# A change to a kernel

A Trainium2 kernel in raw Bass. Each change is traced through the code before it is run; then its result is given, and at the end why.

## The inputs

From the reference program:

~~~python
kernel_name = 'mk_flamingo_gated_d1_seqx_r2_8d81c7'
~~~

The reference program's inputs, by name, type and shape:

~~~text
x: float32 [8, 512, 512]
ctx_1024: float32 [8, 512, 512]
mask_BxS2_ik0: int32 [8, 512]
g_xattn: float32 [1]
g_ffn: float32 [1]
L0_xattn_gamma: float32 [512]
L0_xattn_ctx_gamma: float32 [512]
L0_xattn_Wq: float32 [512, 1024]
L0_xattn_Wkv: float32 [512, 128]
L0_xattn_Wout: float32 [1024, 512]
L0_xattn_Wff1: float32 [512, 4096]
L0_xattn_Wff2: float32 [2048, 512]
L0_ffn_slot_query: float32 [1, 16, 512]
L0_ffn_d_Wq: float32 [512, 512]
L0_ffn_d_Wk: float32 [512, 512]
L0_ffn_d_Wv: float32 [512, 512]
L0_ffn_d_Wo: float32 [512, 512]
L0_ffn_d_bq: float32 [512]
L0_ffn_d_bk: float32 [512]
L0_ffn_d_bv: float32 [512]
L0_ffn_d_bo: float32 [512]
L0_ffn_c_Wq: float32 [512, 512]
L0_ffn_c_Wk: float32 [512, 512]
L0_ffn_c_Wv: float32 [512, 512]
L0_ffn_c_Wo: float32 [512, 512]
L0_ffn_c_bq: float32 [512]
L0_ffn_c_bk: float32 [512]
L0_ffn_c_bv: float32 [512]
L0_ffn_c_bo: float32 [512]
L0_ffn_e_ln_g: float32 [16, 512]
L0_ffn_e_ln_b: float32 [16, 512]
L0_ffn_e_W1: float32 [16, 512, 2048]
L0_ffn_e_b1: float32 [16, 2048]
L0_ffn_e_Wg: float32 [16, 512, 2048]
L0_ffn_e_bg: float32 [16, 2048]
L0_ffn_e_W2: float32 [16, 2048, 512]
L0_ffn_e_b2: float32 [16, 512]
~~~

## The kernel

This version passes the check below. Parts that the changes do not touch are left out, as marked.

~~~python
import concourse.bass as bass
from concourse import mybir
from contextlib import ExitStack
F32 = mybir.dt.float32
F32R = mybir.dt.float32r
I32 = mybir.dt.int32
ALU = mybir.AluOpType
ACT = mybir.ActivationFunctionType
AX = mybir.AxisListType
P = 128
B, S, D = 8, 512, 512
KT = D // P
TT = S // P
H, DH = 16, 64
HP = H // 2
FF = 2048
NS, E = 16, 16
# ... lines 18 to 23 stand in the diff
def products(hi_lo_w, hi_lo_m):
    (w_hi, w_lo), (m_hi, m_lo) = hi_lo_w, hi_lo_m
    return ((w_hi, m_hi), (w_hi, m_lo), (w_lo, m_hi))
class Memory:
    def __init__(self, nc, stage, whole, taken=None):
        self.nc, self.stage, self.whole, self.taken = nc, stage, whole, taken
    def sbuf(self, name, shape, dtype=F32):
        return self.stage.enter_context(self.nc.sbuf_tensor(name, shape, dtype))
    def bank(self, name):
        return self.stage.enter_context(self.nc.psum_tensor(name, [P, 512], F32))
    def sem(self, name):
        if self.taken is None:
            return self.whole.enter_context(self.nc.semaphore(name))
        self.taken.append(self.nc.alloc_semaphore(name=name))
        return self.taken[-1]
def rows_mean_var(nc, stats, mean, var, half):
    col = lambda i: stats[:, :, i:i + 1].rearrange("p n o -> p (n o)")
    v = nc.vector
    v.tensor_tensor(half, col(1), col(4), ALU.subtract)
    v.tensor_tensor(mean, col(1), col(4), ALU.add)
    v.tensor_tensor(var, col(2), col(5), ALU.add)
    v.drain()
    v.tensor_scalar(mean, mean, 0.5, None, ALU.mult)
    v.tensor_scalar(half, half, 0.5, None, ALU.mult)
    v.tensor_scalar(var, var, 1.0 / D, None, ALU.mult)
    v.drain()
    v.tensor_tensor(half, half, half, ALU.mult)
    v.drain()
    v.tensor_tensor(var, var, half, ALU.add)
    v.drain()
def load_piece(sp, place, xnT_d, pair, i, arrival):
    k, tok = i // TT, slice(i % TT * P, (i % TT + 1) * P)
    for part, t in enumerate(place):
        for j in range(2):
            sp.dma_start(plain(t[:, 2 * j:2 * j + 2, :]), xnT_d[part, 2 * pair + j, :, k::2, tok]).then_inc(arrival, 16)
# ... lines 59 to 84 left out
def several_blocks(nc, whole, taken, I, ident, gates, x1_d, x1_out_of_first, x1_stores):
    with ExitStack() as stage:
        mem = Memory(nc, stage, whole, taken)
# ... lines 88 to 93 left out
        wq = mem.sbuf("all_wq", [P, KT, H * DH])
        wkv = mem.sbuf("all_wkv", [P, KT, 3 * DH])
        wo = mem.sbuf("all_wo", [P, HP, D])
        gam = mem.sbuf("all_gam", [P, 2, KT])
        ones, bias = mem.sbuf("all_ones", [1, P]), mem.sbuf("all_bias", [1, S])
# ... lines 99 to 104 left out
        nT = mem.sbuf("all_nT", [P, 2, KT, S])
        kk = mem.sbuf("all_k", [P, S])
        val = mem.sbuf("all_v", [P, TT, 2, DH])
        mem.sbuf("all_around_first_weights", [P, 4 * 1024])
        qT = mem.sbuf("all_q", [P, HP, S])
        prob, pT = mem.sbuf("all_prob", [P, S]), mem.sbuf("all_pT", [P, S])
        top, total = mem.sbuf("all_top", [P, 1]), mem.sbuf("all_total", [P, 1])
        acc = mem.sbuf("all_acc", [P, HP, S])
# ... lines 113 to 124 left out
        half = [slice(0, DH), slice(DH, P)]
# ... lines 126 to 130 left out
        def sync(sp):
# ... lines 132 to 134 left out
            sp.dma_start(wkv[:, :, 0:DH], wkv_v[:, :, 0:DH]).then_inc(weights_in, 16)
            sp.dma_start(wkv[:, :, DH:3 * DH], wkv_v).then_inc(weights_in, 16)
# ... lines 137 to 148 left out
        def tensor(pe):
            begin(pe)
            pe.wait_ge(weights_in, 96)
            with pe.Fori(0, B) as b:
# ... lines 153 to 162 left out
                for j in range(TT):
                    for k in range(KT):
                        last = nc.tensor.matmul(bank[1][:, j * DH:(j + 1) * DH], nT[:, 0, k, j * P:(j + 1) * P], wkv[:, k, P:P + DH],
# ... lines 166 to 173 left out
                for n, (i, odd, t) in enumerate(turns):
# ... lines 175 to 178 left out
                    nc.tensor.matmul(bank[0][:, :], ones[:, :], bias[:, :], start=False, stop=True).then_inc(pe_step, 1)
# ... lines 180 to 193 left out
        def scalar(act):
            begin(act)
            act.wait_ge(weights_in, 96)
            with act.Fori(0, B) as b:
# ... lines 198 to 206 left out
                for i in range(HP):
                    last = nc.scalar.activation(qT[:, i, :], bank[i][:, :], ACT.Copy, scale=DH ** -0.5)
# ... lines 209 to 212 left out
        def vector(dve):
            begin(dve)
            nc.vector.memset(ones[:, :], 1.0)
            dve.wait_ge(weights_in, 96)
            with dve.Fori(0, B) as b:
# ... lines 218 to 234 left out
                for odd in range(2):
                    last = nc.vector.tensor_copy(val[:, :, odd, :], bank[1][:, 0:TT * DH].rearrange("p (j v) -> p j v", j=TT))
# ... lines 237 to 240 left out
                        nc.vector.tensor_reduce(top[:, :], bank[0][:, :], AX.X, ALU.max)
                        nc.vector.drain()
                        nc.vector.tensor_scalar(top[:, :], top[:, :], -1.0, None, ALU.mult).then_inc(dve_step, 1)
                        after(dve, act_step, A + block * 2 + (3 + odd + 1))
                        nc.vector.tensor_reduce(total[:, :], prob[:, :], AX.X, ALU.add)
                        nc.vector.drain()
                        nc.vector.reciprocal(total[:, :], total[:, :])
                        nc.vector.drain()
                        nc.vector.tensor_scalar(prob[:, :], prob[:, :], total[:, 0:1], None, ALU.mult).then_inc(dve_step, 1)
                        after(dve, pe_step, T + block * 6 + (3 + 3 * odd + 2))
                        nc.vector.tensor_copy(pT[:, :], bank[1][:, :]).then_inc(dve_step, 1)
                        after(dve, pe_step, T + block * 6 + (3 + 3 * odd + 3))
                        nc.vector.tensor_copy(acc_blocks[half[odd], bass.ds(block, 1), :].rearrange("p o q -> p (o q)"), bank[2][half[odd], 0:P]).then_inc(dve_step, 1)
                after(dve, pe_step, T + PE_N)
                for t in range(TT):
                    last = nc.vector.scalar_tensor_tensor(x_rows[:, t, :], bank[4 + t][:, :], gates[:, 0:1], x_rows[:, t, :], ALU.mult, ALU.add)
                last.then_inc(dve_step, 1)
    return SeveralBlocks(sync, tensor, scalar, vector)
def cross_attention(nc, whole, taken, I, ident, gates, many, first, x1_d, xnT_d, t_d, PIECES):
    x1_out = whole.enter_context(nc.semaphore("x1_out"))
    several_steps = several_blocks(nc, whole, taken, I, ident, gates, x1_d, x1_out, B * (TT * 16))
    with ExitStack() as stage:
        mem = Memory(nc, stage, whole, taken)
        pair_bank = lambda name: stage.enter_context(nc.psum_tensor(name, [P, 2, 512], F32))
        x_v = I["x"].rearrange("b (t p) d -> b p t d", p=P)
        x1_v = x1_d.rearrange("b (t p) d -> b p t d", p=P)
        mask = I["mask_BxS2_ik0"]
        wq_hi = mem.sbuf("wq_hi", [P, KT, H * DH], F32R)
        wq_lo = mem.sbuf("wq_lo", [P, KT, H * DH], F32R)
        wkv_hi = mem.sbuf("wkv_hi", [P, KT, 3 * DH], F32R)
        wkv_lo = mem.sbuf("wkv_lo", [P, KT, 3 * DH], F32R)
        wo_hi = mem.sbuf("wo_hi", [P, HP, D], F32R)
        wo_lo = mem.sbuf("wo_lo", [P, HP, D], F32R)
        gam = mem.sbuf("gam", [P, 2, KT])
        minus = mem.sbuf("minus", [P, P], F32R)
        first_bias = mem.sbuf("first_bias", [P, B])
        start = mem.sbuf("start", [1, B], I32)
        ones = mem.sbuf("att_ones", [1, P])
        live, dead = mem.sbuf("live", [P, P]), mem.sbuf("dead", [P, P])
        mask_i = live[:, :].bitcast(I32)
        inv_count, k_sum = (mem.sbuf(n, [P, 1]) for n in ("inv_count", "k_sum"))
        ROWS = TT + 1
        stats = mem.sbuf("stats", [P, ROWS, 6])
# ... lines 284 to 289 stand in the diff
        nT_lo = mem.sbuf("nT_lo", [P, KT, S], F32R)
        cT_hi = mem.sbuf("cT_hi", [P, KT, P], F32R)
        cT_lo = mem.sbuf("cT_lo", [P, KT, P], F32R)
        k_hi = [mem.sbuf(f"k_hi{i}", [P, P], F32R) for i in range(2)]
        k_lo = [mem.sbuf(f"k_lo{i}", [P, P], F32R) for i in range(2)]
        v_hi = [mem.sbuf(f"v_hi{i}", [P, 3 * DH], F32R) for i in range(2)]
        v_lo = [mem.sbuf(f"v_lo{i}", [P, 3 * DH], F32R) for i in range(2)]
# ... lines 297 to 304 stand in the diff
        prob_lo = mem.sbuf("prob_lo", [P, 2, S], F32R)
        inv = mem.sbuf("inv", [P, 2, S])
        acc = mem.sbuf("acc", [P, 2, S])
        oT_hi = mem.sbuf("oT_hi", [P, HP, S], F32R)
        oT_lo = mem.sbuf("oT_lo", [P, HP, S], F32R)
        x_rows = mem.sbuf("x_rows", [P, TT, D])
        piece_place = [mem.sbuf(f"piece_{n}", [P, 4, P], F32R) for n in ("sum", "high")]
        SC, MX, OB = (pair_bank(n) for n in ("att_scores", "att_maxima", "att_out"))
        G = [mem.bank(f"att_general{i}") for i in range(2)]
        two = lambda ap: ap.rearrange("p i s -> p (i s)")
        raw_wkv = inv[:, 0, :].rearrange("p (k n) -> p k n", k=KT)
        raw_wq = [two(x_rows[:, 0:2, :]), two(x_rows[:, 2:4, :]), two(prob[:, :, :]), two(acc[:, :, :])]
        raw_wo = raw_wq[0:2]
        wo_pairs = lambda t, j: two(t[:, 2 * j:2 * j + 2, :])
        bias_rows = dead[0:B * TT, 0:P]
        mask_rows = live[0:B * TT, 0:P].bitcast(I32)
        small = x_rows[0:1, 0, :]
        live_col = inv[0:B * TT, 1, 0:1]
        key_bias = inv[:, 1, 32:32 + B * TT]
        flag_place = inv[0:1, 1, 64:64 + 6 * B * TT]
        live_f, rank, from_end, is_first = (flag_place[:, i * B * TT:(i + 1) * B * TT].rearrange("o (b j) -> o b j", j=TT) for i in range(4))
        best, begin, several = (flag_place[:, 4 * B * TT + i * B:4 * B * TT + (i + 1) * B] for i in range(3))
        flat = lambda ap: ap.rearrange("o b j -> o (b j)")
        first_in = [mem.sem(f"first_in{t}") for t in range(2)]
        x_in, c_in, mask_in, masks_in = (mem.sem(n) for n in ("x_in", "c_in", "mask_in", "masks_in"))
        gam_in, gates_in, wkv_in = (mem.sem(n) for n in ("gam_in", "gates_in", "wkv_in"))
        wq_in = [mem.sem(f"wq_in{k}") for k in range(KT)]
        wo_in = [mem.sem(f"wo_in{k}") for k in range(2)]
        xres_in, xnT_out = mem.sem("xres_in"), mem.sem("xnT_out")
        ident_ready, consts, bias_ready, flags_turned, firsts_ready, firsts_spread, start_ready = (
            mem.sem(n) for n in ("ident_ready", "consts", "bias_ready", "flags_turned", "firsts_ready", "firsts_spread", "start_ready"))
        wq_hi_done, wq_lo_pool, wq_lo_dve, wkv_done, wo_done = (mem.sem(n) for n in ("wq_hi_done", "wq_lo_pool", "wq_lo_dve", "wkv_done", "wo_done"))
        var_ready, rstd_ready, c_normed, x_normed = (mem.sem(n) for n in ("var_ready", "rstd_ready", "c_normed", "x_normed"))
        g_ready, g_free = mem.sem("g_ready"), mem.sem("g_free")
        x_hi_done, c_hi_done, q_hi_done, keys_ready = (mem.sem(n) for n in ("x_hi_done", "c_hi_done", "q_hi_done", "keys_ready"))
        max_scores, max_taken, m_turned, m_heads_ready = (mem.sem(n) for n in ("max_scores", "max_taken", "m_turned", "m_heads_ready"))
        scores, hi_probs, probs, low_probs, heads_out, inv_ready, heads_taken, o_done, out_ready, x_added = (
            mem.sem(n) for n in ("scores", "hi_probs", "probs", "low_probs", "heads_out", "inv_ready", "heads_taken", "o_done", "out_ready", "x_added"))
        many_ready = mem.sem("many_ready")
        piece_in, piece_made, piece_out = (mem.sem(f"piece_{n}") for n in ("in", "made", "out"))
        pieces_of = lambda b: [2 * b - 2, 2 * b - 1] if 1 <= b <= PIECES // 2 else []
        q_scale = DH ** -0.5
        halves = [slice(0, DH), slice(DH, P)]
        order = [("x", 0, k) for k in range(KT)]
        order += [("q", 0, 0), ("q", 0, 1), ("q", 0, 2), ("c", 0, 0), ("q", 0, 3), ("kv", 0, 0)] + [("q", 0, i) for i in range(4, HP)]
        order += [("x", 1, k) for k in range(KT)] + [("c", 1, 0), ("kv", 1, 0)]
        for b in range(B - 1):
            order += [("q", b + 1, i) for i in range(HP)]
            if b + 2 < B:
                order += [("x", b + 2, k) for k in range(KT)] + [("c", b + 2, 0), ("kv", b + 2, 0)]
        use = {what: n for n, what in enumerate(order)}
        bank_of = lambda *what: (SC, MX)[what[2] // 2][:, what[2] % 2, :] if what[:2] == ("x", 0) else G[use[what] % 2]
        turned = lambda *what: use[what] + 1
        late = B - 2
        def out_banks(b):
            return [G[0][:, :], G[1][:, :], MX[:, 0, :], MX[:, 1, :]] if b >= late else [SC[:, 0, :], SC[:, 1, :], MX[:, 0, :], MX[:, 1, :]]
        rows_of = lambda n: slice(0, ROWS) if n > 4 else slice(1, ROWS) if n % 2 else slice(0, 1)
        max_bank = lambda b, i: SC if b == 0 and i % 2 else MX
        with nc.Block() as block:
            @block.sync
            def _(sp):
# ... lines 366 to 394 left out
                for b in range(B):
                    firsts.append(sp.value_load(start[0:1, b:b + 1], min_val=0, max_val=S - P))
# ... lines 397 to 440 left out
            def _(pe):
# ... lines 442 to 465 left out
                def keys_values(b):
# ... lines 467 to 476 left out
                    for k in range(KT):
                        for c, w in products((cT_hi, cT_lo), (wkv_hi, wkv_lo)):
                            last = nc.tensor.matmul(bank[:, P:P + DH], c[:, k, :], w[:, k, P:P + DH], start=n == 0, stop=n == 3 * KT - 1)
# ... lines 480 to 513 left out
                def turn_maxima(b):
# ... lines 515 to 517 left out
                    for t in range(TT):
                        last = nc.tensor.transpose(OB[0:MC, 0, t * P:(t + 1) * P], m_rows[:, t, :], ident[:, :])
                    last.then_inc(m_turned, 1)
                def pair_scores(b, i):
# ... lines 522 to 531 left out
                    for half, odd in zip(halves, range(2)):
                        at = odd * DH + i
                        last = nc.tensor.matmul(SC[:, odd, :], minus[half, at:at + 1].to_broadcast([DH, P]), m_heads[half, :], start=False, stop=True)
                    last.then_inc(scores, 1)
                def pair_out(b, i):
                    hi, lo = v_hi[b % 2], v_lo[b % 2]
                    cols = [slice(DH, 3 * DH), slice(0, P)]
                    pe.wait_ge(hi_probs, b * HP + i + 1)
                    if b or i:
                        pe.wait_ge(heads_taken, b * HP + i)
                    for odd in range(2):
                        nc.tensor.matmul(OB[:, odd, :], hi[:, cols[odd]], prob_hi[:, odd, :], start=True, stop=False)
                        nc.tensor.matmul(OB[:, odd, :], lo[:, cols[odd]], prob_hi[:, odd, :], start=False, stop=False)
                    pe.wait_ge(low_probs, b * HP + i + 1)
                    for odd in range(2):
                        last = nc.tensor.matmul(OB[:, odd, :], hi[:, cols[odd]], prob_lo[:, odd, :], start=False, stop=True)
                    last.then_inc(heads_out, 1)
                def output(b, i, tiles=range(TT)):
                    pe.wait_ge(o_done, b * HP + i + 1)
                    banks = out_banks(b)
                    for t in tiles:
                        if i == 0 and b > late:
                            pe.wait_ge(x_added, late * TT + t + 1)
                        if i == 0 and t == 0 and b == late:
                            pe.wait_ge(g_free, len(order))
                        if i == 0 and t == 0 and b < late:
                            pe.wait_ge(probs, (b + 1) * HP)
                        if i == 0 and t == 2 and b <= late:
                            pe.wait_ge(max_taken, (b + 2) * HP)
                        for n, (o, w) in enumerate(products((oT_hi, oT_lo), (wo_hi, wo_lo))):
                            last = nc.tensor.matmul(banks[t], o[:, i, t * P:(t + 1) * P], w[:, i, :],
                                                    start=i == 0 and n == 0, stop=i == HP - 1 and n == 2)
                        if i == HP - 1:
                            last.then_inc(out_ready, 1)
                def last_outputs(b):
                    pe.wait_ge(o_done, (b + 1) * HP)
                    for t in range(TT):
                        output(b, HP - 2, [t])
                        output(b, HP - 1, [t])
                pe.wait_ge(ident_ready, 1)
                pe.wait_ge(bias_ready, 1)
                nc.tensor.transpose(OB[:, 0, 0:B * TT], bias_rows, ident[0:B * TT, 0:B * TT])
                nc.tensor.matmul(OB[0:1, 1, 0:B * TT], live_col, ident[0:B * TT, 0:B * TT], start=True, stop=True).then_inc(flags_turned, 1)
                turn_first()
                pe.wait_ge(firsts_ready, 1)
                nc.tensor.matmul(OB[:, 1, 0:B * TT], ones[:, :], flat(is_first), start=True, stop=True).then_inc(firsts_spread, 1)
                for i in range(3):
                    queries(0, i)
                turn_context(0)
                queries(0, 3)
                keys_values(0)
                for i in range(4, HP):
                    queries(0, i)
                    if i < HP - 1:
                        maxima(0, 2 * i - 8)
                        maxima(0, 2 * i - 7)
                turn_x(1, 0)
                maxima(0, HP - 2)
                turn_x(1, 1)
                maxima(0, HP - 1)
                turn_x(1, 2)
                turn_x(1, 3)
                turn_context(1)
                turn_maxima(0)
                keys_values(1)
                for b in range(B):
                    for i in range(HP):
                        pair_scores(b, i)
                        if b + 1 < B:
                            queries(b + 1, i)
                            if i:
                                maxima(b + 1, i - 1)
                        elif i + 1 < HP:
                            output(late, i + 1)
                        else:
                            output(b, 0)
                            output(b, 1)
                        pair_out(b, i)
                    if b + 1 < B:
                        maxima(b + 1, HP - 1)
                    if b == late:
                        output(b, 0)
                        turn_maxima(b + 1)
                    elif b + 1 == B:
# ... lines 616 to 638 left out
            def _(act):
# ... lines 640 to 663 left out
                def logarithms(b, i):
# ... lines 665 to 667 left out
                    for odd in range(2):
                        nc.scalar.activation(inv[halves[odd], i % 2, :], OB[halves[1 - odd], odd, :], ACT.Ln)
                def inverses(b, i):
                    act.drain()
                    nc.scalar.activation(inv[:, i % 2, :], inv[:, i % 2, :], ACT.Exp, scale=-1.0).then_inc(inv_ready, 1)
# ... lines 673 to 730 left out
            def _(pool):
# ... lines 732 to 735 left out
                nc.gpsimd.memset(plain(m_heads[:, :]), 0.0).then_inc(consts, 1)
                nc.gpsimd.memset(m_rows[:, :, :], 0.0).then_inc(consts, 1)
# ... lines 738 to 786 left out
            def _(dve):
# ... lines 788 to 825 left out
                def keys_values(b):
                    dve.wait_ge(g_ready, turned("kv", b, 0))
                    bank, par = bank_of("kv", b, 0), b % 2
                    mid = slice(DH, P)
                    nc.vector.tensor_copy(k_hi[par][:, :], bank[:, 0:P])
                    nc.vector.tensor_copy(v_hi[par][:, mid], bank[:, P:P + DH])
                    nc.vector.drain()
                    nc.vector.tensor_tensor(k_max[:, :], plain(k_hi[par][:, :]), live[:, :], ALU.mult)
                    nc.vector.tensor_tensor(k_lo[par][:, :], bank[:, 0:P], plain(k_hi[par][:, :]), ALU.subtract)
                    nc.vector.tensor_tensor(v_lo[par][:, mid], bank[:, P:P + DH], plain(v_hi[par][:, mid]), ALU.subtract).then_inc(g_free, 1)
                    nc.vector.drain()
                    nc.vector.tensor_reduce(k_sum[:, :], plain(k_max[:, :]), AX.X, ALU.add)
                    nc.vector.drain()
                    nc.vector.tensor_tensor(k_sum[:, :], k_sum[:, :], inv_count[:, :], ALU.mult)
                    nc.vector.drain()
                    nc.vector.scalar_tensor_tensor(k_max[:, :], dead[:, :], k_sum[:, 0:1], plain(k_max[:, :]), ALU.mult, ALU.add).then_inc(keys_ready, 1)
                    nc.vector.drain()
                def low_queries(b, i):
                    dve.wait_ge(q_hi_done, b * HP + i + 1)
                    nc.vector.scalar_tensor_tensor(q_lo[:, i, :], bank_of("q", b, i)[:, :], q_scale, plain(q_hi[:, i, :]),
                                                   ALU.mult, ALU.subtract).then_inc(g_free, 1)
                def maxima(b, i):
                    dve.wait_ge(max_scores, b * HP + i + 1)
                    tops = m_rows[:, :, i:i + DH + 1:DH].rearrange("p t o -> p o t")
                    nc.vector.tensor_reduce(tops, max_bank(b, i)[:, :, :].rearrange("p o (t k) -> p o t k", t=TT), AX.X, ALU.max).then_inc(max_taken, 1)
                def maxima_by_head(b):
                    dve.wait_ge(m_turned, b + 1)
                    nc.vector.tensor_copy(m_heads[0:MC, :], OB[0:MC, 0, :]).then_inc(m_heads_ready, 1)
                def low_probs_of(b, i):
                    dve.wait_ge(probs, b * HP + i + 1)
                    nc.vector.tensor_tensor(two(prob_lo[:, :, :]), two(prob[:, :, :]), two(plain(prob_hi[:, :, :])), ALU.subtract).then_inc(low_probs, 1)
                def normalise(b, i):
                    dve.wait_ge(inv_ready, b * HP + i + 1)
                    if b * HP + i >= 2:
                        dve.wait_ge(o_done, b * HP + i - 1)
                    for half, odd in zip(halves, range(2)):
                        last = nc.vector.tensor_tensor(acc[half, i % 2, :], OB[half, odd, :], inv[half, i % 2, :], ALU.mult)
                    last.then_inc(heads_taken, 1)
                def add_rows(b, tiles):
                    dve.wait_ge(xres_in, (b + 1) * (TT * 16))
                    for t in tiles:
                        dve.wait_ge(out_ready, b * TT + t + 1)
                        nc.vector.scalar_tensor_tensor(x_rows[:, t, :], out_banks(b)[t], gates[:, 0:1], x_rows[:, t, :],
                                                       ALU.mult, ALU.add).then_inc(x_added, 1)
                nc.vector.memset(ones[:, :], 1.0)
                def split_wq(k):
                    dve.wait_ge(wq_hi_done, k + 1)
                    nc.vector.tensor_tensor(wq_lo[:, k, :], raw_wq[k], plain(wq_hi[:, k, :]), ALU.subtract).then_inc(wq_lo_dve, 1)
                dve.wait_ge(masks_in, 16)
                nc.vector.tensor_scalar(bias_rows, mask_rows, 0.0, MASKED, ALU.is_equal, ALU.mult)
                for j in range(TT):
                    nc.vector.memset(from_end[:, :, j:j + 1], float(TT - j))
                nc.vector.drain()
                nc.vector.tensor_reduce(live_col, bias_rows, AX.X, ALU.max).then_inc(bias_ready, 1)
                dve.wait_ge(ident_ready, 1)
                nc.vector.tensor_scalar(minus[:, :], ident[:, :], -1.0, None, ALU.mult)
                dve.wait_ge(flags_turned, 1)
                nc.vector.tensor_copy(key_bias, OB[:, 0, 0:B * TT])
                nc.vector.tensor_scalar(flat(live_f), OB[0:1, 1, 0:B * TT], MASKED / 2, None, ALU.is_ge)
                nc.vector.drain()
                nc.vector.tensor_tensor(rank, live_f, from_end, ALU.mult)
                nc.vector.drain()
                nc.vector.tensor_scalar(rank[:, :, TT - 1:TT], rank[:, :, TT - 1:TT], 0.5, None, ALU.max)
                nc.vector.drain()
                nc.vector.tensor_reduce(best, rank, AX.X, ALU.max)
                nc.vector.drain()
                nc.vector.tensor_tensor(is_first, rank, best.unsqueeze(2).to_broadcast([1, B, TT]), ALU.is_equal).then_inc(firsts_ready, 1)
                nc.vector.tensor_scalar(begin, best, 1.0, None, ALU.max)
                nc.vector.drain()
                nc.vector.tensor_scalar(begin, begin, float(-P), float(S), ALU.mult, ALU.add)
                nc.vector.tensor_tensor(rank, live_f, is_first, ALU.subtract)
                nc.vector.drain()
                nc.vector.tensor_copy(start[:, :], begin).then_inc(start_ready, 1)
                nc.vector.tensor_reduce(several, rank, AX.X, ALU.max)
                row_stats(0, range(1, ROWS))
                variances(range(1, ROWS))
                dve.wait_ge(rstd_ready, 1)
                for t in range(TT):
                    nc.vector.tensor_scalar(xin[:, t, :], xin[:, t, :], mean(1 + t), rstd[:, 1 + t:2 + t], ALU.subtract, ALU.mult).then_inc(x_normed, 1)
                dve.wait_ge(gam_in, 32)
                split_wq(0)
                low_x(0, 0)
# ... lines 908 to 916 left out
                places = [(slice(0, DH), slice(0, DH)), (slice(DH, 3 * DH), slice(0, P))]
# ... lines 918 to 929 left out
                dve.wait_ge(firsts_spread, 1)
                spread_first = OB[:, 1, 0:B * TT]
# ... lines 932 to 1005 left out
class FirstGroup:
    def __init__(self, nc, whole, plan, I, xnT_d):
        self.nc, self.I, self.xnT_d = nc, I, xnT_d
        self.raw, self.w1, (self.b12, self.b11, self.b21), self.a21 = plan
        self.b12_in = whole.enter_context(nc.semaphore("ff_first_b12_in"))
        self.raw_in, self.a_hi, self.first_lo, *self.factor_in = (whole.enter_context(nc.semaphore(f"ff_first_{n}")) for n in ("raw_in", "a_hi", "a_lo", "b11_in", "b21_in"))
# ... lines 1012 to 1031 left out
def feed_forward(nc, whole, taken, I, gates, early, turned_place, x_stats, load_slot, x1_begun, x1_d, xnT_d, t_d, made_pieces):
    with ExitStack() as stage:
        mem = Memory(nc, stage, whole)
# ... lines 1035 to 1047 left out
        for name in ("b22", "t2", "t1", "b12", "b11", "b21", "t3", "t4"):
            slots[name] = mem.sbuf(f"ff_{name}", [P, 2, 2, S], F32R)
        factor = [slots[n] for n in ("b11", "b21", "t2", "t1", "b22", "t3", "t4")]
        first, second, gate0, gate1 = ([mem.sbuf(f"ff_{n}{i}", [P, S]) for i in range(2)] for n in ("first", "second", "gate0", "gate1"))
        u = [mem.sbuf(f"u{i}", [P, 2, 2, S], F32R) for i in range(4)]
# ... lines 1053 to 1084 left out
        flat = lambda t: t.rearrange("p k s -> p (k s)")
# ... lines 1086 to 1413 left out
        def gpsimd(pool):
# ... lines 1415 to 1427 left out
            def low_w1(f):
                raw, (hi, lo) = raw_of(f), [w1_of(f)[:, part] for part in range(2)]
                flat = lambda t: t.rearrange("p i n -> p (i n)")
                if f >= PLAIN:
                    pool.wait_ge(a_hi, a_hi_count(f))
                    tt(flat(lo[:, 0:2, :]), raw[:, 0, :], flat(plain(hi[:, 0:2, :])), ALU.subtract)
# ... lines 1434 to 1436 left out
                tt(flat(lo[:, 2:6, :]), s_sums[:, :], flat(plain(hi[:, 2:6, :])), ALU.subtract).then_inc(w1_lo, 1)
# ... lines 1438 to 1582 left out
    sbuf = lambda name, shape: stack.enter_context(nc.sbuf_tensor(name, shape, F32))
# ... lines 1584 to 1586 left out
    sbuf("to_slot_vectors", [P, 3 * KT * FF + 18 * 256 + 576])
    vectors = {f"{n}_col": sbuf(f"d_b{n}_col", [P, KT]) for n in "kq"}
    vectors["sq"] = sbuf("sq", [NS, D])
    return w, xin, vectors
def load_slot_vectors(sp, I, vectors, small_in):
    sp.dma_start(vectors["sq"][:, :], I["L0_ffn_slot_query"].rearrange("o s d -> (o s) d")).then_inc(small_in, 16)
    for n in "kq":
        sp.dma_start(vectors[f"{n}_col"][:, :], I[f"L0_ffn_d_b{n}"].rearrange("(k p) -> p k", p=P), allow_slow_non_contiguous=True).then_inc(small_in, 16)
class SlotSteps:
    def __init__(self, second_rows, turn_weights, make_queries, make_products, turn_first_rows, first_copies, first_statistics, keep_queries, keep_products, keep_first_rows):
        self.second_rows = second_rows
        self.turn_weights, self.make_queries, self.make_products, self.turn_first_rows = turn_weights, make_queries, make_products, turn_first_rows
        self.first_copies, self.first_statistics = first_copies, first_statistics
        self.keep_queries, self.keep_products, self.keep_first_rows = keep_queries, keep_products, keep_first_rows
def slot_attention(nc, whole, I, ident, x_stats, slot_w, weights_in, wo_in, xin, x_in, vectors, small_in, ff, x1_stored, ff_down, low_bytes, o2T, hT, x1_d, yT_d):
    with ExitStack() as stage:
        mem = Memory(nc, stage, whole)
        x_v = x1_d.rearrange("b (t p) d -> b p t d", p=P)
        CH = P // SD
        with ExitStack() as after_prelude:
            over = Memory(nc, after_prelude, whole)
            over.sbuf("values_out_weights_place", [P, 2, KT, D])
            over.sbuf("second_w1_first_part", [P, D])
            e_gain, e_shift, h_in, o1 = (over.sbuf(n, [P, D]) for n in ("e_gain", "e_shift", "h_in", "o1"))
            oT = over.sbuf("oT_s", [P, KT, P])
            b2 = over.sbuf("e_b2_rows", [E, D])
            bo_rows = over.sbuf("bo_rows", [P, D])
        with ExitStack() as plan:
            plan.enter_context(nc.sbuf_tensor("to_second_w1", [P, (low_bytes - 4 * KT * FF) // 4 - B * TT * 6], F32))
            second_w1 = plan.enter_context(nc.sbuf_tensor("e_w1_1", [P, KT, FF], F32))
        bias_rows = [second_w1[32 * n:32 * n + E, KT - 1, :] for n in range(2)]
        mem.sbuf("slot_weights_place", [P, 4, KT, D])
        every = mem.sbuf("every", [NS, P])
        mean, var, rstd, half = (mem.sbuf(f"y_{n}", [P, B * TT]) for n in ("mean", "var", "rstd", "half"))
        columns = mem.sbuf("slot_columns", [P, 32])
# ... lines 1622 to 1628 stand in the diff
            pass
        A = [mem.sbuf(f"A_{part}", [P, KT, HS], F32R) for part in ("hi", "lo")]
        wkT = mem.sbuf("wkT", [P, KT, D])
        y = mem.sbuf("y", [P, TT, D])
        mem.sbuf("y_xin_place", [P, TT, D])
        with nc.sbuf_tensor("e_wg_0", [P, KT, FF], F32) as first_wg:
            pass
        yn = [mem.sbuf(f"yn_{part}", [P, 2, TT, D], F32R) for part in ("hi", "lo")]
        with nc.sbuf_tensor("e_w2_0", [P, FF // P, D], F32) as first_w2:
            pass
        yT = [mem.sbuf(f"yT_{part}", [P, KT, S], F32R) for part in ("hi", "lo")]
        pT = [second_pT, [mem.sbuf(f"pT_{part}_odd", [P, TT, HS], F32R) for part in ("hi", "lo")]]
        prob = mem.sbuf("d_prob", [P, 2, S])
        z = mem.sbuf("z", [P, 2, D])
        with nc.sbuf_tensor("e_wg_1", [P, KT, FF], F32) as second_wg:
            pass
        zT = mem.sbuf("zT", [P, KT, SH, B, NS])
        with nc.sbuf_tensor("e_w2_1", [P, FF // P, D], F32) as second_w2:
            pass
        wq, wk, wv, wo = (slot_w[n] for n in "qkvo")
        sq, bk_col, bq_col = (vectors[n] for n in ("sq", "k_col", "q_col"))
        down_ready, down_taken, all_tiles = ff_down
        mem.sbuf("vectors_place", [P, 18 * 256 + 576 + D + 2 * 8])
        own_rows = mem.sbuf("own_rows", [P, CH])
        sqT = mem.sbuf("sqT", [P, KT, NS])
        qT = mem.sbuf("qT", [P, KT, NS])
        q_diag = mem.sbuf("q_diag", [P, KT, CH, NS])
        G = [mem.bank(f"slot_general{i}") for i in range(6)]
        SC = [mem.bank(f"slot_scores{i}") for i in range(2)]
        w1_in, wg_in, w2_in = ([mem.sem(f"e_{n}_in{i}") for i in range(2)] for n in ("w1", "wg", "w2"))
        gains_in, bias_in = mem.sem("d_gains_in"), mem.sem("e_bias_in")
        y_ready, yn_hi_done, yn_lo_done, *yT_out = (mem.sem(f"d_{n}") for n in ("y_ready", "yn_hi", "yn_lo", "yT_hi_out", "yT_lo_out"))
        g_ready, g_hi, g_free = (mem.sem(f"d_{n}") for n in ("g_ready", "g_hi", "g_free"))
        scored, nb_ready, exps = (mem.sem(f"d_{n}") for n in ("scored", "nb_ready", "exps"))
        built, copied, kept = (mem.sem(f"d_{n}") for n in ("built_by_pe", "copied_by_act", "kept_by_dve"))
# ... lines 1664 to 1684 left out
        flat = lambda t, i: t[:, 2 * i:2 * i + 2, :].rearrange("p t n -> p (t n)")
# ... lines 1686 to 1900 left out
        def scalar(act):
            def probs(b):
                for i in range(2):
                    act.wait_ge(g_ready, done("p", b, i))
                    nc.scalar.copy(flat(pT[b % 2][0], i), bank_of("p", b, i)[:, :]).then_inc(g_hi, 1)
# ... lines 1906 to 1984 left out
        def vector(dve):
            def prob_lows(b):
                for i in range(2):
                    dve.wait_ge(g_hi, split_done["p", b, i])
                    nc.vector.tensor_tensor(flat(pT[b % 2][1], i), bank_of("p", b, i)[:, :], plain(flat(pT[b % 2][0], i)), ALU.subtract).then_inc(g_free, 1)
# ... lines 1990 to 1997 left out
            def inverse(b):
                dve.wait_ge(exps, (b + 1) * 2)
                nc.vector.reciprocal(inv[b % 2], total)
                nc.vector.drain()
            def sums(b, i):
                dve.wait_ge(g_ready, done("z", b, i))
                nc.vector.tensor_scalar(z[:, i, :], bank_of("z", b, i)[:, :], inv[b % 2][:, i:i + 1], None, ALU.mult).then_inc(g_free, 1)
# ... lines 2005 to 2090 left out
def experts(nc, whole, I, ident, hT, o2T, early_w, w1_in, wg_in, w2_in, bias_rows, bias_in):
    with ExitStack() as stage:
        mem = Memory(nc, stage, whole)
# ... lines 2094 to 2330 left out
def token_attention(nc, whole, I, ident, gates, low_bytes, early_weights, o2T, bo_place, x1_d, yT_d, out):
    lent, wo, wqT, bias, wk_in, wv_in, wo_in, c_small_in = early_weights
    wk, wv = (lent[:, i, :, :] for i in (1, 2))
    with ExitStack() as stage:
        mem = Memory(nc, stage, whole)
# ... lines 2336 to 2339 left out
        PB = TT // 2
        HALF = P // 2
        bias_k = mem.sbuf("bias_k", [P, B, HS])
        top, total = (mem.sbuf(f"c_{n}", [P, PB, 2 * SH]) for n in ("top", "total"))
        kT = mem.sbuf("c_kT", [P, KT, P])
        v_biased = mem.sbuf("v_biased", [P, KT, P])
        used = 4 * (B * HS + 4 * PB * SH + 2 * KT * P)
        mem.sbuf("c_filler", [P, (low_bytes - 4 * KT * FF - used) // 4])
# ... lines 2348 to 2350 left out
        yT = [[mem.sbuf(f"c_yT_{part}0", [P, KT, S], F32R) for part in ("hi", "lo")]]
# ... lines 2352 to 2361 left out
        yT.append([mem.sbuf(f"c_yT_{part}1", [P, KT, S], F32R) for part in ("hi", "lo")])
# ... lines 2363 to 2369 left out
        SC = [mem.bank(f"c_scores{i}") for i in range(PB)]
        TB = [mem.bank(f"c_turned{i}") for i in range(PB)]
        OB = [mem.bank(f"c_out{i}") for i in range(TT)]
# ... lines 2373 to 2378 left out
        spare, every_bank = [*TB, *OB], [*TB, *OB, *SC]
# ... lines 2380 to 2406 left out
        with nc.Block() as block:
# ... lines 2408 to 2442 left out
            def _(pe):
# ... lines 2444 to 2497 left out
                def sums(b):
# ... lines 2499 to 2503 left out
                    for t in range(TT):
# ... lines 2505 to 2507 left out
                        for r in range(HT):
                            for a, w in products([p[:, j, t % 2, r, :] for p in values_of(b)], [w[:, b, r, :] for w in VW]):
                                last = nc.tensor.matmul(OB[t][:, :], a, w, start=n == 0, stop=n == 3 * HT - 1)
# ... lines 2511 to 2613 left out
            def _(dve):
# ... lines 2615 to 2635 left out
                def low_parts(b):
                    for j in range(PB):
                        dve.wait_ge(p_hi, b * PB + j + 1)
                        flat = [p[:, j].rearrange("p t r n -> p (t r n)") for p in values_of(b)]
                        nc.vector.tensor_tensor(flat[1], turned_bank(b, j)[:, :], plain(flat[0]), ALU.subtract).then_inc(p_lo, 1)
                def add_to_x(b):
                    dve.wait_ge(x_in[b % 2], arrived(b, 16))
                    for t in range(TT):
                        dve.wait_ge(summed, b * TT + t + 1)
                        nc.vector.scalar_tensor_tensor(xs[b % 2][:, t, :], OB[t][:, :], gates[:, 1:2], xs[b % 2][:, t, :], ALU.mult, ALU.add).then_inc(x_done, 1)
# ... lines 2646 to 2668 left out
                for k in range(KT):
                    for g in range(CH):
                        keys_low(k, g)
                dve.wait_ge(w_ready, made("v"))
                nc.vector.tensor_tensor(v_biased[:, :, :], of_bank("v")[:, :].rearrange("p (k n) -> p k n", k=KT),
                                        bias["v"][:, :].unsqueeze(2).to_broadcast([P, KT, P]), ALU.add).then_inc(w_free, 1)
                dve.wait_ge(w_hi, hi_done["bo",])
                nc.vector.tensor_tensor(bo_rows[SD:HALF], bo[SD:HALF], plain(bo_rows[SD:HALF]), ALU.subtract).then_inc(w_free, 1)
                shift(0)
                for b in range(2):
                    values_low(b)
                normalise(0)
                for b in range(2, 4):
                    values_low(b)
                shift(1)
                for b in range(4, B):
                    values_low(b)
                for b in range(B - 2):
                    low_parts(b)
                    normalise(b + 1)
                    shift(b + 2)
                    if b == B - 3:
                        normalise(B - 1)
                        low_parts(B - 2)
                    add_to_x(b)
                low_parts(B - 1)
                add_to_x(B - 2)
                add_to_x(B - 1)
def gated_block(nc, I, out):
    scratch = lambda name, shape: nc.dram_tensor(name, shape, F32, kind="Internal").ap()
    x1_d = scratch("x1", [B, S, D])
    xnT_d = scratch("xnT", [2, B, P, KT, S])
    t_d = scratch("ff_t_factors", [B // 2, 4, P, 2, 2, S])
    made_pieces = 12
    with ExitStack() as whole:
# ... lines 2704 to 2709 stand in the diff
            first_raw = sbuf(plan, "ff_first_raw", [P, 2, KT * P])
            sbuf(plan, "ff_first_stats_place", [P, B * TT * 6])
            first_w1 = reserved(plan, "ff_first_w1", [P, 2, 7, HK])
            sbuf(plan, "ff_first_other_places", [P, 2 * 2 * 7 * HK + 3 * KT * S])
            first_b = [reserved(plan, f"ff_first_b{n}", [P, 2, 2, S]) for n in ("12", "11", "21")]
            sbuf(plan, "ff_first_sums_place", [P, 2 * KT * S + 8 * S + 3 * KT * S])
            first_a21 = reserved(plan, "ff_first_a21", [P, 2, 2, HK])
        with ExitStack() as plan:
            turned_place = [plan.enter_context(nc.sbuf_tensor(f"ff_t_{n}", [P, 4, P], F32R)) for n in ("sum", "high")]
        first = FirstGroup(nc, whole, (first_raw, first_w1, first_b, first_a21), I, xnT_d)
        taken = []
        x1_begun = cross_attention(nc, whole, taken, I, ident, gates, many, first, x1_d, xnT_d, t_d, made_pieces)
        with nc.sbuf_tensor("bo_place", [P, D], F32R) as bo_place:
            pass
        o2T = sbuf(whole, "o2T", [P, KT, P])
        with ExitStack() as until_experts:
            hT = sbuf(until_experts, "hT", [P, KT, E, B])
            with ExitStack() as until_slots:
                x_stats = sbuf(until_slots, "x_stats", [P, B * TT, 6])
                slot_w_in, slot_wo_in, slot_x_in, slot_small_in = (whole.enter_context(nc.semaphore(f"slot_{n}_in")) for n in ("weights", "wo", "x", "small"))
                with ExitStack() as place:
                    slot_w, slot_x, slot_vectors = slot_places(nc, place, expert_low_bytes())
                def load_slot(sp, what):
                    if what == "rows":
                        load_slot_vectors(sp, I, slot_vectors, slot_small_in)
                        sp.dma_start(slot_x[:, :, :], x1_d.rearrange("b (t p) d -> b p t d", p=P)[0]).then_inc(slot_x_in, 16)
                    else:
                        for w in what:
                            sp.dma_start(slot_w[w][:, :, :], I[f"L0_ffn_d_W{w}"].rearrange("(k p) n -> p k n", p=P)).then_inc(slot_wo_in if w in "vo" else slot_w_in, 16)
                ff, x1_stored, ff_down = feed_forward(nc, whole, taken, I, gates, first, turned_place, x_stats, load_slot, x1_begun, x1_d, xnT_d, t_d, made_pieces)
                early_w, w1_in, wg_in, w2_in, bias_rows, bias_in = slot_attention(nc, whole, I, ident, x_stats, slot_w, slot_w_in, slot_wo_in, slot_x, slot_x_in, slot_vectors, slot_small_in,
                                                              ff, x1_stored, ff_down, expert_low_bytes(), o2T, hT, x1_d, xnT_d)
            early_weights = experts(nc, whole, I, ident, hT, o2T, early_w, w1_in, wg_in, w2_in, bias_rows, bias_in)
        token_attention(nc, whole, I, ident, gates, 4 * KT * E * B + expert_low_bytes(), early_weights, o2T, bo_place, x1_d, xnT_d, out)
INPUTS = ["x", "ctx_1024", "mask_BxS2_ik0", "g_xattn", "g_ffn"] + [f"L0_xattn_{n}" for n in (
# ... lines 2745 to 2747 left out
def kernel(**inputs):
# ... lines 2749 to 2757 left out
    out = nc.dram_tensor("out", [B, S, D], F32, kind="ExternalOutput").ap()
    gated_block(nc, I, out)
    return run_bass_kernel_spmd(nc, [arrays], core_ids=[0]).results[0]["out"]
~~~

## The check

Each version is built for the chip and then run in the instruction-level simulator with its race detector on. The run must end, and the outputs must be finite and agree with the reference within bounds. A version can fail by a data race, a semaphore race, a deadlock, NaN or inf, wrong values, a read of memory that it has not written, or a refusal by the build. The simulator fills memory that was never written with NaN and refuses most reads of bytes that still belong to an earlier tile.

## Change 1, to the kernel above

~~~diff
--- before.py
+++ after.py
@@ -18,6 +18,7 @@
 SH, SD = 16, 32
 HS = SH * NS
 EPS = 1e-5
+LINE = 256
 MASKED = -1e30
 def plain(ap):
     return ap.bitcast(F32)
@@ -284,6 +285,9 @@
         mv = mem.sbuf("mean_var", [P, ROWS, 2])
         spread, rstd = (mem.sbuf(n, [P, ROWS]) for n in ("spread", "rstd"))
         mean = lambda n: mv[:, n, 0:1]
+        MC = DH + HP
+        m_rows = mem.sbuf("m_rows", [P, TT, MC])
+        mem.sbuf("att_to_next_line", [P, 224 // 4])
         xin = mem.sbuf("xin", [P, TT, D])
         craw = mem.sbuf("craw", [P, D])
         nT_hi = mem.sbuf("nT_hi", [P, KT, S], F32R)
@@ -297,8 +301,6 @@
         k_max = mem.sbuf("k_max", [P, P], F32R)
         q_hi = mem.sbuf("q_hi", [P, HP, S], F32R)
         q_lo = mem.sbuf("q_lo", [P, HP, S], F32R)
-        MC = DH + HP
-        m_rows = mem.sbuf("m_rows", [P, TT, MC])
         m_heads = mem.sbuf("m_heads", [P, S], F32R)
         prob = mem.sbuf("prob", [P, 2, S])
         prob_hi = mem.sbuf("prob_hi", [P, 2, S], F32R)
@@ -1622,7 +1624,8 @@
         shift, top, nb, total, mv, *inv = (columns[:, 2 * i:2 * i + 2] for i in (0, 1, 2, 3, 5, 4, 10))
         last_rstd, spare_col = columns[:, 22:23], columns[:, 30:31]
         sd, bv_col, stat1 = columns[:, 12:13], columns[:, 16:16 + KT], columns[:, 24:30]
-        used = 4 * (B * TT * 6 + 4 * KT * D + P + 4 * B * TT + 32)
+        mem.sbuf("slot_to_next_line", [P, LINE // 2 // 4])
+        used = 4 * (B * TT * 6 + 4 * KT * D + P + 4 * B * TT + 32) + LINE // 2
         second_pT = [mem.sbuf(f"pT_{part}_even", [P, TT, HS], F32R) for part in ("hi", "lo")]
         mem.sbuf("slot_filler", [P, (low_bytes - used) // 4 - 2 * TT * HS])
         with nc.sbuf_tensor("e_w1_0", [P, KT, FF], F32) as first_w1:
@@ -2704,6 +2707,7 @@
         sbuf = lambda stack, name, shape: stack.enter_context(nc.sbuf_tensor(name, shape, F32))
         ident, gates = sbuf(whole, "ident", [P, P]), sbuf(whole, "gates", [P, 2])
         many = whole.enter_context(nc.sbuf_tensor("many", [1, 1], I32))
+        sbuf(whole, "to_next_line", [P, LINE // 4 // 4])
         reserved = lambda plan, name, shape: plan.enter_context(nc.sbuf_tensor(name, shape, F32R))
         HK = KT // 2 * P
         with ExitStack() as plan:
~~~

### Trace

1. The hunks in order.
 - `LINE = 256` is a new constant.
 - In `cross_attention`, `MC` and `m_rows` move ahead of `xin`, followed by a 224-byte pad `att_to_next_line`.
 - The old `MC`/`m_rows` lines after `q_lo` go.
 - In `slot_attention`, a 128-byte pad precedes `second_pT`, and `used` grows by 128.
 - In `gated_block`, a 64-byte pad `to_next_line` follows `many`.
 - No semaphore, PSUM bank, wait or operand shape changes.

2. Names. `MC = DH + HP` is 72, and both terms are module constants. The printed users of `m_rows` are the PE transpose in `turn_maxima`, the Pool memset and `maxima`, all inside the later block, so the name exists. `m_rows` is `[128, 4, 72]`, 1152 bytes, as before. `LINE` is defined at module level before both functions run. The pads are never accessed, so no unwritten byte is read through them.

3. Slot arithmetic. The new pad holds `256 // 2 // 4` = 32 floats, 128 bytes. `used` gains 128, so `slot_filler` loses 32 floats. The place after it, `first_w1`, therefore keeps its offset. Only `second_pT` moves, by 128 bytes. The separate plan `to_second_w1` counts from the stage start and neither gains nor loses. `used` appears in the filler expression after its update, so the sum stays consistent.

4. The whole-kernel pad has `256 // 4 // 4` = 16 floats, 64 bytes. It comes before `first_raw`, `turned_place`, `bo_place` and every stage, so plans and real tiles shift equally. Does any address reservation count from zero? The printed ones are relative allocations on the same stack; `low_bytes` is measured from the base of `x_stats`, just below the slot stage. That closes for the printed lines.

5. Space in `cross_attention`, in bytes, with each tile rounded to 32.
 - Whole: 512+32+32+64 = 640.
 - Weights through `wo_lo`: 71680.
 - Small tiles from `gam` to `rstd`: 2464.
 - `m_rows` plus pad: 1376.
 - `xin` through `q_lo`: 69120.
 - `m_heads` through the pieces: 67584.
 - Total: 640+71680+2464+1376+69120+67584 = 212864.

 The Trainium skill gives 224 KiB less 16 KiB of descriptor scratch, 212992. The margin is 128 bytes. The growth is 288 from 212576. Any builder constants would need to fit in those 128 bytes; the printed lines do not show them. The pads land `xin` on a 256-byte line exactly if 128 bytes precede `ident`, which would make the total exactly 212992. It fits, with no slack.

6. Now the overlap with `FirstGroup`, whose places are planned over the attention stage. From the stage base:
 - raw 0..4096, then 768 of stats;
 - `first_w1` 4864..19200, filler to 72448;
 - b12 72448..80640, b11 to 88832, b21 to 97024;
 - filler to 154368, a21 to 158464.

 Old `m_rows` sat at 143264..144416, in filler. New `m_rows` sits at 74144..75296, inside b12.

7. Question: can b12 arrive while `m_rows` is live? `m_rows` is written by `tops` reductions for each pair and last read by `turn_maxima(7)`, issued at the end of trip b=6, signalled by `m_turned`. The old residents of b12 include `live`, `dead`, statistics and `xin`. Keys of batch 7 are made one trip earlier, in b=5. A load gated only on those would meet the later maxima of batch 7. A load gated on the final queries or later reads would come close to, or after, the maxima turn. The loading lines and their waits are left out, so the order cannot be settled here. It remains a possible race.

8. The other early places. b11 formerly lay over `xin`, `craw` and `nT_hi`, and still does. b21 lay over `nT_hi` and `nT_lo`, and still does. a21 covered the tail of `prob_hi` and most of `prob_lo`; with a 224-byte shift it covers the same two. `first_w1` stays over the query weights, which do not move. No new neighbour enters those.

9. `m_rows` contents. Pool zeroes all 72 columns, then DVE writes columns `i` and `i+64`; PE transposes all of `m_rows[:, t, :]`. Unwritten columns keep Pool's zero provided nothing else lands there before the last turn, which is step 7's condition again. Operands keep fp32 and SBUF placement; the tile's start is 32-byte aligned and each operand starts a whole number of floats into it, so the skill's element-alignment rule holds.

10. Weighing: the riskiest items are `m_rows` inside the b12 place and the full SBUF. The second adds up to the limit without exceeding it. For the first, no printed line gives b12 an issue point before `turn_maxima(7)`. With slot sums balanced and plans shifting together, the forecast is a narrow pass, with a data race as the main alternative.

Verdict before the run: it passes the check (chance of passing: 54 in 100).

### Result

The version was refused by the build.

~~~text
AssertionError: ran out of SBUF while allocating tensor piece_high (dt.float32r[128, 4, 128]); need 2048B, have 2016B (base=227328, top=229344)
  line 2763, in kernel: gated_block(nc, I, out)
  line 2725, in gated_block: x1_begun = cross_attention(nc, whole, taken, I, ident, gates, many, first, x1_d, xnT_d, t_d, made_pieces)
  line 313, in cross_attention: piece_place = [mem.sbuf(f"piece_{n}", [P, 4, P], F32R) for n in ("sum", "high")]
  line 32, in sbuf: return self.stage.enter_context(self.nc.sbuf_tensor(name, shape, dtype))
~~~

## Trying a fix

The message belongs to the allocation of `piece_high`: its base is 227328 and the top is 229344, so 2016 bytes remain for 2048. Taking the stage to 229376 overshoots by 32 bytes. Step 5 got the total of 212864 right but took the limit 32 bytes too high. `att_to_next_line` sets it off: without its 224 bytes the stage would end at 229152. Dropping the pad alone would leave `xin` off the line. The small tiles and `m_rows` take 3616 bytes, 32 above a multiple of 256. A repair must put one 32-byte tile behind all large ones. `start` serves; `m_rows` plus `stats` fill 1280 bytes between `q_lo` and `m_heads`, which also keeps `m_rows` out of the b12 place of step 7.

~~~diff
--- before.py
+++ after.py
@@ -276,5 +276,4 @@
         minus = mem.sbuf("minus", [P, P], F32R)
         first_bias = mem.sbuf("first_bias", [P, B])
-        start = mem.sbuf("start", [1, B], I32)
         ones = mem.sbuf("att_ones", [1, P])
         live, dead = mem.sbuf("live", [P, P]), mem.sbuf("dead", [P, P])
@@ -282,11 +281,7 @@
         inv_count, k_sum = (mem.sbuf(n, [P, 1]) for n in ("inv_count", "k_sum"))
         ROWS = TT + 1
-        stats = mem.sbuf("stats", [P, ROWS, 6])
         mv = mem.sbuf("mean_var", [P, ROWS, 2])
         spread, rstd = (mem.sbuf(n, [P, ROWS]) for n in ("spread", "rstd"))
         mean = lambda n: mv[:, n, 0:1]
-        MC = DH + HP
-        m_rows = mem.sbuf("m_rows", [P, TT, MC])
-        mem.sbuf("att_to_next_line", [P, 224 // 4])
         xin = mem.sbuf("xin", [P, TT, D])
         craw = mem.sbuf("craw", [P, D])
@@ -302,4 +297,7 @@
         q_hi = mem.sbuf("q_hi", [P, HP, S], F32R)
         q_lo = mem.sbuf("q_lo", [P, HP, S], F32R)
+        MC = DH + HP
+        m_rows = mem.sbuf("m_rows", [P, TT, MC])
+        stats = mem.sbuf("stats", [P, ROWS, 6])
         m_heads = mem.sbuf("m_heads", [P, S], F32R)
         prob = mem.sbuf("prob", [P, 2, S])
@@ -312,4 +310,5 @@
         x_rows = mem.sbuf("x_rows", [P, TT, D])
         piece_place = [mem.sbuf(f"piece_{n}", [P, 4, P], F32R) for n in ("sum", "high")]
+        start = mem.sbuf("start", [1, B], I32)
         SC, MX, OB = (pair_bank(n) for n in ("att_scores", "att_maxima", "att_out"))
         G = [mem.bank(f"att_general{i}") for i in range(2)]
~~~

The small tiles ahead of `xin` now take 2304 bytes, so `xin` and `m_heads` start on 256-byte lines. The stage ends at 229152, 192 below the top. The b11, b21 and a21 places keep the large tiles they covered before the change; the b12 place only loses `start` and `stats`. The remaining risk is a later stage, where the 64-byte whole-kernel pad or a left-out reservation may not fit; that keeps the chance below certainty. Chance of passing: 83 in 100.

The patched version passed the check.

The run confirms that the patched layout builds and passes the check; it was not run on a chip. The patch cures the fault, giving up the pad and the early `m_rows`. "must put one 32-byte tile behind" is too strong: packing `inv_count` and `k_sum` into one tile saves 32 bytes too. "only loses `start` and `stats`" is false: `start` lay below `b12`, which covers 160 more bytes of `xin`.

## Why change 1 failed

The rule comes from the message: the builder gives a tile room only up to its own top, and the tiles of the whole kernel and of the open stage add up under it. Before the change the same tiles took 212576 bytes of the 212832 available. The 256 bytes left over protected these lines, and two pads of 288 bytes together exceeded them. The slot pad belongs to another stage.

On a chip. The build refuses this version, so no program exists and nothing reaches a chip.

The trace in hindsight. Step 5 went wrong. Its tile sum is right, but it set that against 212992 and closed with "It fits, with no slack". It took the Trainium skill's approximate 208 KiB as an exact limit. It also inferred 128 bytes ahead of `ident` from the alignment of `xin`, which the message's base bears out, and then assumed that nothing was reserved at the other end. The room from `ident` up is 160 bytes less than the round figure: those 128 bytes and 32 at the upper end. Step 5 itself noted that builder constants had to fit in 128 bytes; a sum that used all of them left the fit unproved. Step 10 repeated the error with "without exceeding it".

The possible race of step 7, `m_rows` inside the `b12` place, was never run, since the build refused first. The patched version does not have it: there `m_rows` lies at 143104 to 144256 from the stage base, in the filler between `b21` and `a21`. The offsets of step 6 recount correctly.

To carry over. When tiles or pads are added to a stage whose tiles nearly fill SBUF, add up every padded tile to the byte and treat a documented "≈208 KiB" as approximate. A total that fits such a figure only if the builder reserves nothing more has not been shown to fit.
